# Decoder block: agent attention, cross-attention and mixture-of-experts feed-forward

A Trainium2 kernel in raw Bass, and a series of changes to it. Each change is traced through the code, then its result is given.

The kernel works on groups of 16 batch rows (1024 tokens, T = 8 tiles of 128), and `run` pipelines it: pass `both(e, g)` does the feed-forward of group e and the attention of group g = e + 1. The eight PSUM banks are split into rings: `att` has four banks, and `h1`, `h3`, `c` and `y` have one each; `wait_free` holds the PE until a bank's previous content in the group has been read (at a bank's first use in a group only `att` waits, for `xattn_added`), and `wait_full` holds the reader until the bank is written. ScalarE applies Silu, VectorE does the normalisations, the gating and the elementwise products, and Pool computes the power for the norms and issues the stores. The result tile `xo` occupies the same SBUF buffer as `xn3`, so both `norm` of `xe` and `result` overwrite what the stores of the previous group read. Engines are ordered only by counting semaphores, with fixed counts per group such as 18 for `hT_ready`, 2 for `out_ready` and 32 for `stored`.

## The inputs

The reference program's inputs, by name, type and shape:

~~~text
x: float32 [128, 64, 128]
ctx_1024: float32 [128, 64, 128]
L0_attn_Wqkv: float32 [128, 3072]
L0_attn_Wo: float32 [1024, 128]
L0_attn_bo: float32 [128]
L0_xattn_Wq: float32 [128, 128]
L0_xattn_Wk: float32 [128, 128]
L0_xattn_Wv: float32 [128, 128]
L0_xattn_Wo: float32 [128, 128]
L0_ffn_gate_w: float32 [16, 128]
L0_ffn_gate_b: float32 [16]
L0_ffn_We1: float32 [16, 128, 64]
L0_ffn_be1: float32 [16, 64]
L0_ffn_We2: float32 [16, 64, 128]
L0_ffn_be2: float32 [16, 128]
L0_ffn_We3: float32 [16, 128, 64]
L0_ffn_be3: float32 [16, 64]
L0_ffn_ws1: float32 [128, 128]
L0_ffn_bs1: float32 [128]
L0_ffn_ws2: float32 [128, 128]
L0_ffn_bs2: float32 [128]
L0_ffn_ws3: float32 [128, 128]
L0_ffn_bs3: float32 [128]
~~~

## The kernel

This version passes the check below. Parts that the changes do not touch are left out, as marked.

~~~python
import numpy as np
import concourse.bass as bass
from concourse import mybir
from contextlib import ExitStack
def decoder_block(nc, x, ctx_in, Wqkv, Wo_a, bo, Wq, Wk, Wv, Wo_x, gate_w, gate_b,
                  We1, be1, We2, be2, We3, be3, ws1, bs1, ws2, bs2, ws3, bs3, out):
    fp32, bf16 = mybir.dt.float32, mybir.dt.bfloat16
    ALU, ACT, AX = mybir.AluOpType, mybir.ActivationFunctionType, mybir.AxisListType.X
    B, S, D = x.shape
    P = 128
    GB = 16
    GROUPS = B // GB
    TOK = GB * S
    T = TOK // P
    QT = 4
    Q = T // QT
    H, POOL, DH = 16, 8, 64
    HI = H * POOL
    XH, XC = 16, 8
    HALF = XH // 2
    E, EG, EI = 16, 4, 64
    EP = E // 2
    CH = 512
    CHUNKS = TOK // CH
    EPS = 1e-5
    AGENT_SCALE = DH ** -0.5 / (S // POOL)
    X_SCALE = XC ** -0.5
    MASKED = -1e9 / X_SCALE
    FAR, FARTHER = 1e30, 1e32
    x_v = x.rearrange("(g b) s d -> g (b s) d", b=GB).rearrange("g (t p) d -> g p t d", p=P)
    c_v = ctx_in.rearrange("(g b) s d -> g (b s) d", b=GB).rearrange("g (t p) d -> g p t d", p=P)
    o_v = out.rearrange("(g b) s d -> g (b s) d", b=GB).rearrange("g (t p) d -> g p t d", p=P)
    att = ["xnT1_0", "xnT1_1", "ctxT_0", "ctxT_1", "KT_0", "KT_1"] + [f"V_{n}" for n in range(4)]
    att += [f"M_{n}" for n in range(8)]
    for q in range(Q):
        att += [f"s1_{2 * q}", f"s1_{2 * q + 1}", f"s2_{q}"]
    for q in range(Q):
        att += [f"p1T_{q}", f"p2T_{q}", f"PX_{2 * q}", f"PX_{2 * q + 1}"]
    att += [f"UT_{n}" for n in range(4)] + [f"U_{n}" for n in range(4)] + ["Ya_0", "Ya_1"]
    att += ["xnT2_0", "xnT2_1", "QT_0", "QT_1", "S_0", "S_1", "S_2", "S_3"]
    for t in range(T):
        att += [f"PT_{2 * t}", f"PT_{2 * t + 1}"]
        if t + 2 < T:
            att += [f"S_{2 * t + 4}", f"S_{2 * t + 5}"]
        att += [f"OL_{t}"] + ([f"Yx_{t - 1}"] if t else [])
    att += [f"Yx_{T - 1}"]
    UNITS = CHUNKS * (EP + 1)
    PAIRED = [k for k in range(UNITS) if k % (EP + 1)]
    pair = [k % (EP + 1) - 1 if k % (EP + 1) else EP for k in range(UNITS)]
    RINGS = {"att": (att, 4),
             "h1": (["xnT3_0"] + [f"H1_{k}" for k in range(UNITS)], 1),
             "h3": (["xnT3_1"] + [f"H3_{k}" for k in range(UNITS)], 1),
             "c": (["gate", "combT_0", "combT_1", "combS"] + [f"C_{k}" for k in PAIRED], 1),
             "y": (["Y_0", "Y_1"], 1)}
    place = {}
    for ring, (names, n) in RINGS.items():
        for at, name in enumerate(names):
            k = at % n
            place[name] = (ring, k, at // n, len(range(k, len(names), n)), at)
    with ExitStack() as ctx:
        def sb(name, shape, dt=fp32):
            return ctx.enter_context(nc.sbuf_tensor(name, shape, dt))
        def sem(name):
            return ctx.enter_context(nc.semaphore(name))
        KQ = sb("KQ", [P, 8, TOK])
# ... lines 66 to 108 left out
        M = sb("M", [P, 2, GB, HI])
# ... lines 110 to 119 left out
        PX = sb("PX", [P, GB, HI])
        UT = sb("UT", [P, GB, HI])
        U = PX
        ctxT = sb("ctxT", [P, TOK])
        Vb = sb("Vb", [P, T, XH // 2, 2, 2 * XC])
        mx = sb("mx", [P, 2, HALF])
        pr = M[:, 0].rearrange("p b h -> p (b h)").rearrange("p (k h s) -> p k h s", k=4, s=S)
        pT = M[:, 1].rearrange("p b h -> p (b h)").rearrange("p (k j q) -> p k j q", k=4, q=P)
        rl = sb("rl", [P, 2 * P])
        On = sb("On", [P, 2, 2, P])
        TE = T * E
        g1 = sb("g1", [P, T])
        g2 = sb("g2", [P, T])
        gs = sb("gs", [P, T * EG])
        rank = sb("rank", [P, T * EG])
        keep = sb("keep", [P, T * EG])
        kb = sb("kb", [P, T * EG])
        ga, gex, orig, sc, tv = [sb(f"gate{k}", [P, T, E]) for k in range(5)]
        gta, gtb = [sb(f"beats{k}", [P, T, EG, EG]) for k in range(2)]
        ps6 = sb("ps6", [P, T * EG, 6])
        oh = sb("oh", [P, 2, T, E])
        comb = sb("comb", [P, T, P])
        combs = sb("combs", [P, T, P], bf16)
        combT = sb("combT", [P, TOK])
        combsT = sb("combsT", [P, TOK], bf16)
        sil = sb("sil", [P, 2, CH])
        hid = sb("hid", [P, 2, CH])
        hT = sb("hT", [P, 2, CH])
        two = [ctx.enter_context(nc.psum_tensor(f"banks{k}", [P, 1024], fp32)) for k in range(4)]
        banks = [two[k // 2][:, 512 * (k % 2):512 * (k % 2) + 512] for k in range(8)]
        bank = {"att": banks[0:4], "h1": banks[4:5], "h3": banks[5:6], "c": banks[6:7], "y": banks[7:8]}
        full = {(r, k): sem(f"{r}{k}_full") for r, (_, n) in RINGS.items() for k in range(n)}
        loaded_w, loaded_m, spread_wo = sem("loaded_w"), sem("loaded_m"), sem("spread_wo")
        const_step, consts, plane_ready = sem("const_step"), sem("consts"), sem("plane_ready")
        setup_ps, setup_cp = sem("setup_ps"), sem("setup_cp")
        x_loaded, c_loaded, xr_ready = sem("x_loaded"), sem("c_loaded"), sem("xr_ready")
        var_ready, rstd_ready, xn_ready, xnT_ready = (
            sem("var_ready"), sem("rstd_ready"), sem("xn_ready"), sem("xnT_ready"))
        var3_ready, rstd3_ready, xn3_ready, xnT3_ready = (
            sem("var3_ready"), sem("rstd3_ready"), sem("xn3_ready"), sem("xnT3_ready"))
        ctxT_ready, Kx_ready, V_ready = sem("ctxT_ready"), sem("Kx_ready"), sem("V_ready")
        pooled_ready, M_ready = sem("pooled_ready"), sem("M_ready")
        d1_ready, d2_ready, e1_ready, e2_ready = sem("d1_ready"), sem("d2_ready"), sem("e1_ready"), sem("e2_ready")
        p2_ready, p1T_ready, p2T_ready = sem("p2_ready"), sem("p1T_ready"), sem("p2T_ready")
        PX_ready, UT_ready, U_ready, attn_added = sem("PX_ready"), sem("UT_ready"), sem("U_ready"), sem("attn_added")
        Qx_ready, dx_ready, pr_ready, pT_ready = sem("Qx_ready"), sem("dx_ready"), sem("pr_ready"), sem("pT_ready")
        On_ready, xattn_added = sem("On_ready"), sem("xattn_added")
        dg_ready, gex_ready, comb_ready, combT_ready = (
            sem("dg_ready"), sem("gex_ready"), sem("comb_ready"), sem("combT_ready"))
        sil_ready, hid_ready, hT_ready = sem("sil_ready"), sem("hid_ready"), sem("hT_ready")
        out_ready, stored = sem("out_ready"), sem("stored")
        vec_a, vec_e = sem("vec_a"), sem("vec_e")
        LINKS_A, LINKS_E = 44, 35
        read = {"gate": (dg_ready, 1, 0), "combT_0": (combT_ready, 3, 0), "combT_1": (combT_ready, 3, 1),
                "combS": (combT_ready, 3, 2)}
        for n in range(2):
            read |= {f"xnT1_{n}": (xnT_ready, 4, n), f"xnT2_{n}": (xnT_ready, 4, 2 + n),
                     f"xnT3_{n}": (xnT3_ready, 2, n), f"ctxT_{n}": (ctxT_ready, 2, n), f"KT_{n}": (Kx_ready, 2, n),
                     f"QT_{n}": (Qx_ready, 2, n), f"Y_{n}": (out_ready, 2, n), f"s2_{n}": (d2_ready, 2, n),
                     f"p1T_{n}": (p1T_ready, 2, n), f"p2T_{n}": (p2T_ready, 2, n), f"Ya_{n}": (attn_added, 2, n)}
        for n in range(4):
            read |= {f"V_{n}": (V_ready, 4, n), f"s1_{n}": (d1_ready, 4, n), f"PX_{n}": (PX_ready, 4, n),
                     f"UT_{n}": (UT_ready, 4, n), f"U_{n}": (U_ready, 4, n)}
        for n in range(8):
            read |= {f"M_{n}": (M_ready, 8, n)}
        for n in range(2 * T):
            read |= {f"S_{n}": (dx_ready, 2 * T, n), f"PT_{n}": (pT_ready, 2 * T, n)}
        for t in range(T):
            read |= {f"OL_{t}": (On_ready, T, t), f"Yx_{t}": (xattn_added, T, t)}
        for k in range(UNITS):
            read[f"H1_{k}"] = (sil_ready, UNITS, k)
            if k in PAIRED:
                read |= {f"H3_{k}": (hid_ready, len(PAIRED), PAIRED.index(k)), f"C_{k}": (hT_ready, UNITS, k)}
            else:
                read[f"H3_{k}"] = (hT_ready, UNITS, k)
        block = ctx.enter_context(nc.Block())
        def ps(name):
            return bank[place[name][0]][place[name][1]]
        def wait_free(pe, g, name):
            ring, k, use, _, at = place[name]
            if use:
                signal, per, n = read[RINGS[ring][0][at - RINGS[ring][1]]]
                pe.wait_ge(signal, g * per + n + 1)
            elif ring == "att":
                pe.wait_ge(xattn_added, T * g)
        def wait_full(eng, g, name):
            ring, k, use, per, _ = place[name]
            eng.wait_ge(full[ring, k], g * per + use + 1)
        def fulled(name):
            return full[place[name][:2]]
        def run(eng, both):
            both(None, 0)
            with eng.Fori(0, GROUPS - 1) as e:
                both(e, e + 1)
            both(GROUPS - 1, None)
        SETUP = [("T", s) for s in range(3)] + [("W", s) for s in range(6)] + [("X", 0)]
        @block.sync
        def _(sp):
            sp.dma_start(wqkv, Wqkv).then_inc(loaded_w, 16)
            sp.dma_start(woa, Wo_a.rearrange("(b p) d -> p b d", p=P)).then_inc(loaded_w, 16)
            for n, w in enumerate((Wq, Wk, Wv, Wo_x)):
                sp.dma_start(xw[:, n, :], w).then_inc(loaded_w, 16)
            sp.dma_start(gw, gate_w).then_inc(loaded_w, 16)
            sp.dma_start(xin[:], x_v[0]).then_inc(x_loaded, 16)
            sp.dma_start(cin[:], c_v[0]).then_inc(c_loaded, 16)
            sp.dma_start(gb[:], gate_b.partition_broadcast(P)).then_inc(loaded_m, 16)
            sp.dma_start(bo_b[:], bo.partition_broadcast(P)).then_inc(loaded_m, 16)
            for w_sb, we, ws in ((w1, We1, ws1), (w3, We3, ws3)):
                sp.dma_start(w_sb[:, 0:E, :], we.rearrange("e d i -> d e i")).then_inc(loaded_m, 16)
                sp.dma_start(w_sb[:, E:E + 2, :], ws.rearrange("d (e i) -> d e i", i=EI)).then_inc(loaded_m, 16)
            sp.dma_start(w2[:, 0:EP, :], We2.rearrange("(p a) i d -> (a i) p d", a=2)).then_inc(loaded_m, 16)
            sp.dma_start(w2[:, EP, :], ws2).then_inc(loaded_m, 16)
            with nc.allow_non_contiguous_dma("biases, a column each, once"):
                for b_sb, be, bs in ((b1, be1, bs1), (b3, be3, bs3)):
                    sp.dma_start(b_sb[:, 0:EP], be.rearrange("(p a) i -> (a i) p", a=2)).then_inc(loaded_m, 16)
                    sp.dma_start(b_sb[:, EP:EP + 1], bs.rearrange("(p a) -> p a", a=1)).then_inc(loaded_m, 16)
            sp.wait_ge(consts, 1)
            sp.dma_start(b2x[0:E, :], be2).then_inc(loaded_m, 16)
            sp.dma_start(b2x[E:E + 1, :], bs2.rearrange("(a d) -> a d", a=1)).then_inc(loaded_m, 16)
            sp.wait_ge(consts, 3)
            sp.wait_ge(setup_cp, len(SETUP))
            for s in range(2):
                for b in range(2):
                    for gq in range(4):
                        sp.dma_start(woM[32 * gq + 16 * b:32 * gq + 16 * b + 16, s, b, :],
                                     xwT[64 * s + 16 * gq:64 * s + 16 * gq + 16, 3, :]).then_inc(spread_wo, 16)
            with sp.Fori(1, GROUPS) as g:
                sp.wait_ge(xr_ready, g)
                sp.dma_start(xin[:], x_v[bass.ds(g, 1)].rearrange("a p t d -> (a p) t d")).then_inc(x_loaded, 16)
                sp.wait_ge(ctxT_ready, 2 * g)
                sp.dma_start(cin[:], c_v[bass.ds(g, 1)].rearrange("a p t d -> (a p) t d")).then_inc(c_loaded, 16)
        @block.gpsimd
        def _(pool):
            steps = [0]
            def step(ins):
                steps[0] += 1
                ins.then_inc(const_step, 1)
                pool.wait_ge(const_step, steps[0])
            step(nc.gpsimd.memset(b2x[:], 0.0))
            nc.gpsimd.memset(mhalf[:], -0.5).then_inc(consts, 1)
            nc.gpsimd.memset(ident[:], 0.0)
            nc.gpsimd.memset(onehot3[:], 0.0)
            nc.gpsimd.memset(maskb[:], 0.0)
            nc.gpsimd.memset(lower[:], 1.0)
            nc.gpsimd.memset(planes[:], 1.0)
            step(nc.gpsimd.memset(bones[:], 0.0))
            step(nc.gpsimd.affine_select(out=ident[:], in_=ident[:], compare_op=ALU.not_equal, fill=1.0, base=0,
                                         pattern=[[-1, P]], channel_multiplier=1))
            nc.gpsimd.tensor_copy(identb[:], ident[:]).then_inc(consts, 1)
            nc.gpsimd.memset(woM[:], 0.0)
            nc.gpsimd.memset(p1T[:], 0.0)
            nc.gpsimd.memset(Vb[:], 0.0)
            nc.gpsimd.memset(xnT[:, TOK:TOK + S], 0.0)
            nc.gpsimd.memset(combs[:], 0.0)
            step(nc.gpsimd.memset(comb[:], 0.0))
            nc.gpsimd.memset(comb[:, :, E:E + 1], 1.0)
            nc.gpsimd.iota(down[:], pattern=[[-1, E]], base=E, channel_multiplier=0,
                           allow_small_or_imprecise_dtypes=True)
            for k in range(3):
                step(nc.gpsimd.affine_select(out=onehot3[:], in_=onehot3[:], compare_op=ALU.not_equal, fill=1.0,
                                             base=-E * k, pattern=[[-1, E]], channel_multiplier=1))
            step(nc.gpsimd.affine_select(out=lower[:], in_=lower[:], compare_op=ALU.is_gt, fill=0.0, base=0,
                                         pattern=[[1, EG], [-1, EG]], channel_multiplier=0))
            step(nc.gpsimd.affine_select(out=planes[:], in_=planes[:], compare_op=ALU.is_ge, fill=0.0, base=0,
                                         pattern=[[-XC, 4], [-4 * XC, 4]], channel_multiplier=1))
# ... lines 285 to 298 left out
            def store(e, c):
                pool.wait_ge(out_ready, CHUNKS * e + c + 1)
                dst = o_v[e] if isinstance(e, int) else o_v[bass.ds(e, 1)].rearrange("a p t d -> (a p) t d")
                pool.dma_start(dst[:, QT * c:QT * c + QT, :], xo[:, QT * c:QT * c + QT, :]).then_inc(stored, 16)
            def both(e, g):
                if e is not None:
                    pool.wait_ge(var3_ready, e + 1)
                    nc.gpsimd.tensor_tensor(rstd[:], ve[:], mhalf[:], ALU.pow).then_inc(rstd3_ready, 1)
                if g is not None:
# ... lines 308 to 310 left out
                    if e is not None:
                        pool.wait_ge(xattn_added, T * g)
                    nc.gpsimd.tensor_tensor(xr[:], xin[:], bo_b[:].unsqueeze(1).to_broadcast([P, T, D]),
                                            ALU.add).then_inc(xr_ready, 1)
# ... lines 315 to 321 left out
            run(pool, both)
            pool.wait_ge(stored, 16 * CHUNKS * GROUPS)
        @block.tensor
        def _(pe):
# ... lines 326 to 328 left out
            for n, (kind, s) in enumerate(SETUP):
# ... lines 330 to 332 left out
                if kind == "T":
                    for k in range(8):
                        c0 = (8 * s + k) * P
                        last = turn_over(dst[:, P * k:P * k + P], wqkv[:, c0:c0 + P], ident[:])
                elif kind == "W":
                    if s == 0:
                        pe.wait_ge(setup_cp, 3)
                    for k in range(8):
# ... lines 341 to 345 left out
                        last = mm(dst[:, c0:c0 + P], a, b, start=True, stop=True)
                else:
                    for k in range(4):
                        turn_over(dst[:, P * k:P * k + P], xw[:, k, :], ident[:])
# ... lines 350 to 355 left out
            def four(g, name, src, n):
                wait_free(pe, g, name)
                for t in range(4):
                    last = turn_over(ps(name)[:, P * t:P * t + P], src[:, 4 * n + t, :], ident[:])
                last.then_inc(fulled(name), 1)
            def up(e, k):
                for ring, w in (("H1", w1), ("H3", w3)):
                    name = f"{ring}_{k}"
                    wait_free(pe, e, name)
                    mm(ps(name)[:], w[:, 2 * pair[k]:2 * pair[k] + 2, :],
                       xnT3[:, CH * (k // (EP + 1)):CH * (k // (EP + 1)) + CH], start=True,
                       stop=True).then_inc(fulled(name), 1)
            def weight(e, k):
                name = f"C_{k}"
                c = k // (EP + 1)
                wait_free(pe, e, name)
                mm(ps(name)[:], spread[:, pair[k], :, :], combsT[:, CH * c:CH * c + CH], start=True,
                   stop=True).then_inc(fulled(name), 1)
            def down_to(e, k):
                c, n = k // (EP + 1), k % (EP + 1)
                name = f"Y_{c}"
                if n == 0:
                    wait_free(pe, e, name)
                pe.wait_ge(hT_ready, UNITS * e + k + 1)
                for t in range(4):
                    mm(ps(name)[:, P * t:P * t + P], hT[:, k % 2, P * t:P * t + P], w2[:, pair[k], :],
# ... lines 382 to 388 left out
            def unit(e, k):
                if e is None:
                    return
                up(e, k)
                if k in PAIRED:
                    weight(e, k)
                if k:
                    down_to(e, k - 1)
            def scores_1(g, n):
                name = f"s1_{n}"
                wait_free(pe, g, name)
                for k in range(4):
                    b = 4 * n + k
                    last = mm(ps(name)[:, P * k:P * k + P], M[:, 0, b, :], xnT[:, S * b:S * b + P],
                              start=True, stop=True)
                last.then_inc(fulled(name), 1)
            def scores_2(g, q):
                name = f"s2_{q}"
                wait_free(pe, g, name)
                for k in range(8):
                    b, r = 8 * q + k, k % 2
                    last = mm(ps(name)[64 * r:64 * r + 64, P * (k // 2):P * (k // 2) + P],
                              xnT[:, S * b:S * b + S], M[:, 1, b, :], start=True, stop=True)
                last.then_inc(fulled(name), 1)
# ... lines 413 to 447 left out
            def turn(g, t):
                for hh in range(2):
                    k = 2 * t + hh
                    name = f"PT_{k}"
                    wait_free(pe, g, name)
                    pe.wait_ge(pr_ready, 2 * T * g + k + 1)
                    src = pr[:, k % 4, :, :].rearrange("p h s -> p (h s)")
                    for j in range(4):
                        last = turn_over(ps(name)[:, P * j:P * j + P], src[:, P * j:P * j + P], ident[:])
                    last.then_inc(fulled(name), 1)
# ... lines 458 to 471 left out
            def project(g, t):
                name = f"Yx_{t}"
                wait_free(pe, g, name)
                pe.wait_ge(On_ready, T * g + t + 1)
                for s in range(2):
                    for r in range(2):
                        last = mm(ps(name)[64 * r:64 * r + 64, 0:P], On[:, t % 2, s, 64 * r:64 * r + 64],
                                  woM[:, s, r, :], start=(s == 0), stop=(s == 1))
                last.then_inc(fulled(name), 1)
            def both(e, g):
# ... lines 482 to 514 left out
                if g is not None:
                    pe.wait_ge(pooled_ready, g + 1)
                    for n in range(8):
                        A = A1 if n < 4 else A2
# ... lines 519 to 607 left out
            def wait_free_unless(g, name, waited):
                before = att[place[name][4] - 4]
                if not before.startswith(waited + "_"):
                    wait_free(pe, g, name)
            run(pe, both)
        @block.scalar
        def _(act):
            cp = nc.scalar.copy
            for n, (kind, s) in enumerate(SETUP):
                act.wait_ge(setup_ps, n + 1)
                src = two[n % 3][:].rearrange("p (k d) -> p k d", d=P)
                if kind == "T":
                    cp(wT[:, 8 * s:8 * s + 8, :], src).then_inc(setup_cp, 1)
                elif kind == "W":
                    dst = (A1, A2, Wvo)[s // 2]
                    cp(dst[:, 8 * (s % 2):8 * (s % 2) + 8, :].rearrange("p (k r) d -> p r k d", r=2),
                       src.rearrange("p (r k) d -> p r k d", r=2)).then_inc(setup_cp, 1)
                else:
                    cp(xwT[:], src[:, 0:4, :])
                    cp(gwT[:], two[n % 3][:, 512:512 + E]).then_inc(setup_cp, 1)
# ... lines 628 to 630 left out
            def moved(g, name, dst, ready, src=None):
                wait_full(act, g, name)
                cp(dst, ps(name)[:] if src is None else src).then_inc(ready, 1)
            def silu(e, k):
                if e is None:
                    return
                wait_full(act, e, f"H1_{k}")
                nc.scalar.activation(sil[:, k % 2, :], ps(f"H1_{k}")[:], ACT.Silu,
                                     bias=b1[:, pair[k]:pair[k] + 1]).then_inc(sil_ready, 1)
            def both(e, g):
# ... lines 641 to 729 left out
        def _(dve):
            V = nc.vector
            dve.wait_ge(consts, 3)
            V.tensor_reduce(plane[:], planes[:], AX, ALU.add).then_inc(plane_ready, 1)
            dve.wait_ge(loaded_m, 16 * 14)
            links = {"a": 0, "e": 0}
            def link(ins, g, kind="a"):
                links[kind] += 1
                signal, per = (vec_a, LINKS_A) if kind == "a" else (vec_e, LINKS_E)
                ins.then_inc(signal, 1)
                dve.wait_ge(signal, per * g + links[kind])
            def norm(g, kind, src, dst, var, rstd_r, count, ready):
                for t in range(T):
                    last = V.bn_stats(stats[:, t, :], src[:, t, :])
                link(last, g, kind)
                even, odd = stats[:, :, 0:3], stats[:, :, 3:6]
                V.tensor_tensor(mean2[:], even[:, :, 1], odd[:, :, 1], ALU.add)
                V.tensor_tensor(diff[:], even[:, :, 1], odd[:, :, 1], ALU.subtract)
                link(V.tensor_tensor(sqd[:], even[:, :, 2], odd[:, :, 2], ALU.add), g, kind)
                V.tensor_scalar(mean[:], mean2[:], 0.5, None, ALU.mult)
                V.tensor_tensor(diff2[:], diff[:], diff[:], ALU.mult)
                link(V.tensor_scalar(sqd2[:], sqd[:], 1.0 / D, EPS, ALU.mult, ALU.add), g, kind)
                V.scalar_tensor_tensor(ve[:], diff2[:], 0.25, sqd2[:], ALU.mult, ALU.add).then_inc(var, 1)
                dve.wait_ge(rstd_r, count)
                for t in range(T):
                    last = V.tensor_scalar(dst[:, t, :], src[:, t, :], mean[:, t:t + 1], rstd[:, t:t + 1],
                                           ALU.subtract, ALU.mult)
                last.then_inc(ready, 1)
            def gate(e):
                def link_e(ins):
                    link(ins, e, "e")
                wait_full(dve, e, "gate")
                lg = ps("gate")[:, 0:T * E].rearrange("p (t e) -> p t e", e=E)
                te = [P, T, E]
                link_e(V.tensor_reduce(g1[:], lg, AX, ALU.max))
                V.tensor_tensor(ga[:], lg, g1[:].unsqueeze(2).to_broadcast(te), ALU.subtract).then_inc(dg_ready, 1)
                dve.wait_ge(gex_ready, e + 1)
                link_e(V.tensor_reduce(g1[:], gex[:], AX, ALU.add))
                link_e(V.reciprocal(g2[:], g1[:]))
# ... lines 769 to 791 left out
                    link_e(V.tensor_reduce(g1[:], tv[:], AX, ALU.max))
                    link_e(V.tensor_tensor(oh[:, k], tv[:], g1[:].unsqueeze(2).to_broadcast(te), ALU.is_equal))
                    link_e(V.tensor_tensor(oh[:, k], oh[:, k], down[:].unsqueeze(1).to_broadcast(te), ALU.mult))
                    link_e(V.tensor_reduce(g2[:], oh[:, k], AX, ALU.max))
                    link_e(V.tensor_tensor(oh[:, k], oh[:, k], g2[:].unsqueeze(2).to_broadcast(te), ALU.is_equal))
                    if k == 0:
                        link_e(V.scalar_tensor_tensor(tv[:], oh[:, 0], -FARTHER, tv[:], ALU.mult, ALU.add))
                link_e(V.tensor_tensor(tv[:], oh[:, 0], oh[:, 1], ALU.add))
                cw = comb[:, :, 0:E]
                link_e(V.tensor_tensor(cw, tv[:], orig[:], ALU.mult))
                link_e(V.tensor_copy(combs[:, :, 0:E], cw))
                link_e(V.tensor_tensor(tv[:], cw, combs[:, :, 0:E], ALU.subtract))
                link_e(V.tensor_copy(combs[:, :, E:2 * E], tv[:]))
                link_e(V.tensor_tensor(tv[:], tv[:], combs[:, :, E:2 * E], ALU.subtract))
                V.tensor_copy(combs[:, :, 2 * E:3 * E], tv[:]).then_inc(comb_ready, 1)
            def hidden(e, k):
                if e is None:
                    return
                wait_full(dve, e, f"H3_{k}")
                dve.wait_ge(sil_ready, UNITS * e + k + 1)
                p = pair[k]
                if k not in PAIRED:
                    V.scalar_tensor_tensor(hT[:, k % 2, :], ps(f"H3_{k}")[:], b3[:, p:p + 1],
                                           sil[:, k % 2, :], ALU.add, ALU.mult).then_inc(hT_ready, 1)
                    return
                V.scalar_tensor_tensor(hid[:, k % 2, :], ps(f"H3_{k}")[:], b3[:, p:p + 1],
                                       sil[:, k % 2, :], ALU.add, ALU.mult).then_inc(hid_ready, 1)
                dve.wait_ge(hid_ready, len(PAIRED) * e + PAIRED.index(k) + 1)
                wait_full(dve, e, f"C_{k}")
                V.tensor_tensor(hT[:, k % 2, :], hid[:, k % 2, :], ps(f"C_{k}")[:], ALU.mult).then_inc(hT_ready, 1)
            def result(e, c):
                if e is None:
                    return
                wait_full(dve, e, f"Y_{c}")
                V.tensor_tensor(xo[:, 4 * c:4 * c + 4, :], xe[:, 4 * c:4 * c + 4, :],
                                ps(f"Y_{c}")[:].rearrange("p (t d) -> p t d", d=D), ALU.add).then_inc(out_ready, 1)
            def soften(g, q):
                for n in (2 * q, 2 * q + 1):
                    wait_full(dve, g, f"s1_{n}")
                    s1 = ps(f"s1_{n}")[:].rearrange("p (b s) -> p b s", s=P)[:, :, 0:S]
                    link(V.tensor_reduce(m1[:, n], s1, AX, ALU.max), g)
                    V.tensor_tensor(e1[:, q, 4 * (n % 2):4 * (n % 2) + 4], s1,
                                    m1[:, n].unsqueeze(2).to_broadcast([P, 4, S]), ALU.subtract).then_inc(d1_ready, 1)
                wait_full(dve, g, f"s2_{q}")
                s2 = ps(f"s2_{q}")[:].rearrange("p (k i) -> p k i", i=POOL)
                link(V.tensor_reduce(m2[:], s2, AX, ALU.max), g)
                V.tensor_tensor(e2[:, q].rearrange("p t (h i) -> p (t h) i", i=POOL), s2,
                                m2[:].unsqueeze(2).to_broadcast([P, QT * H, POOL]), ALU.subtract).then_inc(d2_ready, 1)
            def sums(g, q):
                dve.wait_ge(e2_ready, 2 * g + q + 1)
                e2v = e2[:, q].rearrange("p t (h i) -> p (t h) i", i=POOL)
                link(V.tensor_reduce(l2[:], e2v, AX, ALU.add), g)
                link(V.reciprocal(r2[:], l2[:]), g)
                V.tensor_tensor(e2v, e2v, r2[:].unsqueeze(2).to_broadcast([P, QT * H, POOL]),
                                ALU.mult).then_inc(p2_ready, 1)
                dve.wait_ge(e1_ready, 2 * g + q + 1)
                link(V.tensor_reduce(l1[:], e1[:, q], AX, ALU.add), g)
                link(V.reciprocal(r1[:, 8 * q:8 * q + 8], l1[:]), g)
            def softmax_in(g, t):
                for k in (2 * t, 2 * t + 1):
                    wait_full(dve, g, f"S_{k}")
                    sv = ps(f"S_{k}")[:].rearrange("p (h s) -> p h s", s=S)
                    link(V.tensor_reduce(mx[:, k % 2], sv, AX, ALU.max), g)
                    if k >= 4 and k % 2 == 0:
                        wait_full(dve, g, f"PT_{k - 3}")
                    V.tensor_tensor(pr[:, k % 4], sv, mx[:, k % 2].unsqueeze(2).to_broadcast([P, HALF, S]),
                                    ALU.subtract).then_inc(dx_ready, 1)
            def normalise(g, t):
                name = f"OL_{t}"
                wait_full(dve, g, name)
                link(V.reciprocal(rl[:], ps(name)[:, 256:512]), g)
                V.tensor_tensor(On[:, t % 2].rearrange("p s q -> p (s q)"), ps(name)[:, 0:256], rl[:],
                                ALU.mult).then_inc(On_ready, 1)
            def add_x(g, t):
                wait_full(dve, g, f"Yx_{t}")
                V.tensor_tensor(xe[:, t, :], xr[:, t, :], ps(f"Yx_{t}")[:, 0:P], ALU.add).then_inc(xattn_added, 1)
            def both(e, g):
                links["a"] = links["e"] = 0
                if e is not None:
                    dve.wait_ge(xattn_added, T * e + T)
                    norm(e, "e", xe, xn3, var3_ready, rstd3_ready, e + 1, xn3_ready)
                if g is not None:
                    dve.wait_ge(x_loaded, 16 * g + 16)
                    norm(g, "a", xin, xn, var_ready, rstd_ready, 2 * g + 1, xn_ready)
                    dve.wait_ge(xnT_ready, 4 * g + 2)
                    V.tensor_reduce(pooled[:], xnT[:, 0:TOK].rearrange("p (k s) -> p k s", s=S // POOL), AX,
                                    ALU.add).then_inc(pooled_ready, 1)
                if e is not None:
                    gate(e)
                for k in range(0, 8):
                    hidden(e, k)
                if g is not None:
                    for q in range(Q):
                        soften(g, q)
                        if q == 0:
                            hidden(e, 8)
                    for q in range(Q):
                        sums(g, q)
                elif e is not None:
                    hidden(e, 8)
                result(e, 0)
                for k in range(9, 13):
                    hidden(e, k)
                if g is not None:
                    for n in range(4):
                        wait_full(dve, g, f"U_{n}")
                        V.tensor_tensor(U[:, 4 * n:4 * n + 4, :], ps(f"U_{n}")[:].rearrange("p (b d) -> p b d", d=D),
                                        r1[:, 4 * n:4 * n + 4].unsqueeze(2).to_broadcast([P, 4, D]),
                                        ALU.mult).then_inc(U_ready, 1)
                hidden(e, 13)
                if g is not None:
                    dve.wait_ge(xr_ready, g + 1)
                    for q in range(Q):
                        wait_full(dve, g, f"Ya_{q}")
                        V.tensor_tensor(xr[:, 4 * q:4 * q + 4, :], xr[:, 4 * q:4 * q + 4, :],
                                        ps(f"Ya_{q}")[:].rearrange("p (t d) -> p t d", d=D),
                                        ALU.add).then_inc(attn_added, 1)
                    dve.wait_ge(attn_added, 2 * g + 2)
                    norm(g, "a", xr, xn, var_ready, rstd_ready, 2 * g + 2, xn_ready)
                for k in range(14, 18):
                    hidden(e, k)
                result(e, 1)
                if g is not None:
                    for t in range(T + 3):
                        if t < T:
                            softmax_in(g, t)
                        if 2 <= t < T + 2:
                            normalise(g, t - 2)
                        if t >= 3:
                            add_x(g, t - 3)
                    assert links["a"] == LINKS_A, links
                if e is not None:
                    dve.wait_ge(stored, 16 * CHUNKS * (e + 1))
                    assert links["e"] == LINKS_E, links
            run(dve, both)
_INS = ['x', 'ctx_1024', 'L0_attn_Wqkv', 'L0_attn_Wo', 'L0_attn_bo', 'L0_xattn_Wq', 'L0_xattn_Wk', 'L0_xattn_Wv',
        'L0_xattn_Wo', 'L0_ffn_gate_w', 'L0_ffn_gate_b', 'L0_ffn_We1', 'L0_ffn_be1', 'L0_ffn_We2', 'L0_ffn_be2',
        'L0_ffn_We3', 'L0_ffn_be3', 'L0_ffn_ws1', 'L0_ffn_bs1', 'L0_ffn_ws2', 'L0_ffn_bs2', 'L0_ffn_ws3', 'L0_ffn_bs3']
def kernel(**inputs):
    import concourse.bacc as bacc
    from concourse.bass_utils import run_bass_kernel_spmd
    nc = bacc.Bacc("TRN2", target_bir_lowering=False, num_devices=1)
    arrays, args = {}, []
    for name in _INS:
        a = np.ascontiguousarray(inputs[name])
        arrays[f"in_{name}"] = a
        args.append(nc.dram_tensor(f"in_{name}", a.shape, mybir.dt.from_np(a.dtype), kind="ExternalInput").ap())
    out = nc.dram_tensor("out_x", arrays["in_x"].shape, mybir.dt.float32, kind="ExternalOutput").ap()
    decoder_block(nc, *args, out)
    r = run_bass_kernel_spmd(nc, [arrays], core_ids=[0])
    return r.results[0]["out_x"]
~~~

## The check

Each version is built for the chip and then run in the instruction-level simulator with its race detector on. The run must end, and the outputs must be finite and agree with the reference within bounds. A version can fail by a data race (a PSUM bank conflict among them), a semaphore race, a deadlock, NaN or inf, wrong values, a read of memory that it has not written, or a refusal by the build. The simulator fills memory that was never written with NaN and refuses most reads of bytes that still belong to an earlier tile.

## Change 1, to the kernel above

~~~diff
--- before.py
+++ after.py
@@ -200,8 +200,10 @@
             if use:
                 signal, per, n = read[RINGS[ring][0][at - RINGS[ring][1]]]
                 pe.wait_ge(signal, g * per + n + 1)
-            elif ring == "att":
-                pe.wait_ge(xattn_added, T * g)
+            else:
+                signal, per, _ = read[{"att": f"Yx_{T - 1}", "h1": f"H1_{UNITS - 1}", "h3": f"H3_{UNITS - 1}",
+                                       "c": f"C_{UNITS - 1}", "y": "Y_1"}[ring]]
+                pe.wait_ge(signal, g * per)
         def wait_full(eng, g, name):
             ring, k, use, per, _ = place[name]
             eng.wait_ge(full[ring, k], g * per + use + 1)
~~~

The change makes `wait_free` wait, at the first use of every ring's bank in a group, for the previous group's last reader, where only the `att` ring waited before. Two things are to be checked: whether each named signal reaches `g * per` without needing the instruction held behind the wait, and whether the last name given for each ring covers the last read of every bank in it.

The dictionary's names resolve through `read`: `H1_17` gives `sil_ready` with 18 a group, `H3_17` (17 % 9 = 8, a paired unit) gives `hid_ready` with 16, `C_17` gives `hT_ready` with 18, `Y_1` gives `out_ready` with 2, and `Yx_7` gives `xattn_added` with 8. Groups 0 to g-1 supply exactly 18g, 16g, 18g, 2g and 8g. `run` keeps the feed-forward of group g-1 in pass g-1, so the matmuls that `silu`, `hidden` and `result` need precede group g's first use on the PE. No wait needs what stands behind it, and for group 0 every count is zero.

The rings `h1`, `h3`, `c` and `y` have one bank each, and the names given are the last of their lists. Each increment sits on the reading instruction itself: the `activation` on `H1_17`, the `scalar_tensor_tensor` on `H3_17`, the `tensor_tensor` on `C_17`, the addition on `Y_1`. The four-bank `att` ring gets `xattn_added` at 8g, the same count that the deleted line waited for. All banks are covered.

Verdict: it passes the check.

Result: the version passed the check.

## Change 2, on top of change 1

~~~diff
--- before.py
+++ after.py
@@ -871,6 +871,7 @@
                 links["a"] = links["e"] = 0
                 if e is not None:
                     dve.wait_ge(xattn_added, T * e + T)
+                    dve.wait_ge(stored, 16 * CHUNKS * e)
                     norm(e, "e", xe, xn3, var3_ready, rstd3_ready, e + 1, xn3_ready)
                 if g is not None:
                     dve.wait_ge(x_loaded, 16 * g + 16)
@@ -923,7 +924,6 @@
                             add_x(g, t - 3)
                     assert links["a"] == LINKS_A, links
                 if e is not None:
-                    dve.wait_ge(stored, 16 * CHUNKS * (e + 1))
                     assert links["e"] == LINKS_E, links
             run(dve, both)
 _INS = ['x', 'ctx_1024', 'L0_attn_Wqkv', 'L0_attn_Wo', 'L0_attn_bo', 'L0_xattn_Wq', 'L0_xattn_Wk', 'L0_xattn_Wv',
~~~

The change removes the Vector engine's wait on `stored` at the end of `both` and puts a wait for the earlier groups' stores before `norm` of `xe`. Two things are to be checked: whether `result` writes `xo` only after the previous group's stores have read it, and whether the last group's stores are still waited for before the kernel ends.

Each `store` adds 16 to `stored`, and CHUNKS is 2, so groups 0 to e-1 add 32e, which is `16 * CHUNKS * e`. A store of group e cannot fill that count early, because `store` first waits for `out_ready` at 2e + 1, set by `result(e, 0)`, which stands behind the new wait in the Vector stream. The DMA page of the Trainium skill says that only the full count means all data has landed, and 32e is the full count of every store issued. `norm` and both `result` calls follow the wait, so `xn3` and `xo` are overwritten after those reads. Within a group, `result(e, 1)` writes tiles 4 to 7 while `store(e, 0)` reads 0 to 3.

Pool runs `pool.wait_ge(stored, 16 * CHUNKS * GROUPS)` after `run(pool, both)`, which covers the last group. The Vector engine issues nothing after the removed line in that pass. In every earlier pass that has an e, its next work is `both` for e + 1, whose front wait asks for 32(e + 1). Of the Vector engine that count needs `result(e, 0)` and `result(e, 1)`, both already issued.

Verdict: it passes the check.

Result: the version passed the check.

## Change 3, on top of change 2

~~~diff
--- before.py
+++ after.py
@@ -871,7 +871,6 @@
                 links["a"] = links["e"] = 0
                 if e is not None:
                     dve.wait_ge(xattn_added, T * e + T)
-                    dve.wait_ge(stored, 16 * CHUNKS * e)
                     norm(e, "e", xe, xn3, var3_ready, rstd3_ready, e + 1, xn3_ready)
                 if g is not None:
                     dve.wait_ge(x_loaded, 16 * g + 16)
~~~

The change deletes the Vector engine's wait on `stored` before `norm` of `xe`, the only wait on that semaphore in its stream. Two things are to be checked: whether the first use of the `y` bank in a group still follows the last read by `result`, and whether `result` overwrites `xo` only after the previous group's stores have finished reading it.

For a first use, `wait_free` in the version it starts from takes `Y_1` for ring `y`, so the PE holds `Y_0` of group g until `out_ready` is 2g. Both increments of a group sit on the additions in `result`, which are the reads of that bank. The bank is ordered without `stored`.

`xo` and `xn3` are one buffer. `store(0, 0)` reads it on the SDMA engines, and its only completion signal is the 16 it adds to `stored`. In pass e = 1 the Vector engine now waits for `xattn_added`, then inside `norm` for `rstd3_ready` at 2, and writes `dst[:, 0, :]` of `xn3`. Pool's `pow` sets `rstd3_ready`; that Pool issued the store earlier says nothing about its end, since the DMA page of the Trainium skill makes the completion semaphore the ordering an author has.

So the first write of group 1's normalised tile is unordered against the store still reading group 0's result. `result(1, 0)` overwrites `xo` under the same gap, but `norm` comes first in `both`. Pool's final wait orders no Vector write.

Verdict: it fails with a data race.

Result: the version failed with a data race.

~~~text
RaceCondition: Single-core race (core 0)
WRITE(xn3) without proper synchronization with prior op READ(xn3) that updates stored to 16, but this WRITE only waited on stored >= 0. The prior op is SDMA packets on SWDGE queue 0 (qPoolDynamic) engines 0,1,2,3,4,5,6,7,8,9,10,11,12,13,14,15 (#0 on engine 0).
Prior Instruction I-209 :  PL DMACopy out=[dt.float32@out_x_set:R[Pool_tmp_207][[128, 128], [16384, 4], [1, 128]], R64[Pool_bcreg1_lo:Pool_bcreg1_hi]] in=[dt.float32@xn3_set:[[1024, 128], [128, 4], [1, 128]], R64[Pool_bcreg1_lo:Pool_bcreg1_hi]] queue=qPoolDynamic mode=Copy oob_is_err=True cce_op=AluOpType.bypass single_packet=False ant_dge_precooked=False  update:S[stored]+=16
[cut]
~~~

## Change 4, to the kernel above

~~~diff
--- before.py
+++ after.py
@@ -869,6 +869,7 @@
                 links["a"] = links["e"] = 0
                 if e is not None:
                     dve.wait_ge(xattn_added, T * e + T)
+                    dve.wait_ge(stored, 16 * CHUNKS * e)
                     norm(e, "e", xe, xn3, var3_ready, rstd3_ready, e + 1, xn3_ready)
                 if g is not None:
                     dve.wait_ge(x_loaded, 16 * g + 16)
@@ -921,7 +922,6 @@
                             add_x(g, t - 3)
                     assert links["a"] == LINKS_A, links
                 if e is not None:
-                    dve.wait_ge(stored, 16 * CHUNKS * (e + 1))
                     assert links["e"] == LINKS_E, links
             run(dve, both)
 _INS = ['x', 'ctx_1024', 'L0_attn_Wqkv', 'L0_attn_Wo', 'L0_attn_bo', 'L0_xattn_Wq', 'L0_xattn_Wk', 'L0_xattn_Wv',
~~~

The change moves the Vector engine's wait on `stored` from the end of `both` to before `norm` of `xe` in the next pass, with the count lowered to match. Two things are to be checked: whether `result` writes `xo` only after the previous group's stores have landed, and whether the `h1`, `h3`, `c` and `y` banks, unguarded at first use in `wait_free`, stay ordered across groups.

`result(e, c)` stands behind `dve.wait_ge(stored, 16 * CHUNKS * e)` in the Vector stream, and so does `norm`, which writes `xn3`, the same buffer. Two stores of 16 a group make 32e for groups 0 to e-1. Group e's own stores wait for `out_ready` at 2e + 1 or more, which comes later, from `result(e, 0)` on, so 32e means every earlier store has landed. After the last pass the Vector engine writes nothing, and Pool itself waits for `16 * CHUNKS * GROUPS`.

In `hidden(e-1, 17)` the Vector engine waits for `sil_ready` at 18e, so `H1_17` has been read, then reads `H3_17`, then reads `C_17` in the instruction that brings `hT_ready` to 18e. The PE's product of unit 17 in `down_to` waits for that 18e in pass e-1, before its pass e overwrites `h1`, `h3` or `c`. For `y`, the first matmul into `Y_0` waits for `hT_ready` at 18e + 1, from `hidden(e, 0)`. That instruction follows the `stored` wait, and `store(e-1, 1)` started only after `result(e-1, 1)` had read `Y_1`. All four banks stay ordered.

Verdict: it passes the check.

Result: the version passed the check.
